# A change to a kernel

A Trainium2 kernel in Tile. Each change is traced through the code before it is run; then its result is given, and at the end why.

## The inputs

From the reference program:

~~~python
kernel_name = 'mk_metaformer_d2_conv_nchw128_0a6681'
~~~

The reference program's inputs, by name, type and shape:

~~~text
x: float32 [2, 128, 64, 64]
L0_conv_b1_offw: float32 [2, 128, 1, 1]
L0_conv_b1_offb: float32 [2]
L0_conv_b1_modw: float32 [1, 128, 1, 1]
L0_conv_b1_modb: float32 [1]
L0_conv_b1_regw: float32 [256, 128, 1, 1]
L0_conv_b1_gng: float32 [256]
L0_conv_b1_gnb: float32 [256]
L0_conv_b2_offw: float32 [2, 128, 1, 1]
L0_conv_b2_offb: float32 [2]
L0_conv_b2_modw: float32 [1, 128, 1, 1]
L0_conv_b2_modb: float32 [1]
L0_conv_b2_regw: float32 [256, 128, 1, 1]
L0_conv_b2_gng: float32 [256]
L0_conv_b2_gnb: float32 [256]
L0_conv_b3_offw: float32 [18, 128, 3, 3]
L0_conv_b3_offb: float32 [18]
L0_conv_b3_modw: float32 [9, 128, 3, 3]
L0_conv_b3_modb: float32 [9]
L0_conv_b3_regw: float32 [256, 128, 3, 3]
L0_conv_b3_gng: float32 [256]
L0_conv_b3_gnb: float32 [256]
L0_conv_b4_offw: float32 [98, 128, 7, 7]
L0_conv_b4_offb: float32 [98]
L0_conv_b4_modw: float32 [49, 128, 7, 7]
L0_conv_b4_modb: float32 [49]
L0_conv_b4_regw: float32 [256, 128, 7, 7]
L0_conv_b4_gng: float32 [256]
L0_conv_b4_gnb: float32 [256]
L0_conv_pool_w: float32 [256, 128, 1, 1]
L0_conv_pool_gng: float32 [256]
L0_conv_pool_gnb: float32 [256]
L0_conv_fuse_w: float32 [128, 1280, 1, 1]
L0_conv_fuse_gng: float32 [128]
L0_conv_fuse_gnb: float32 [128]
L0_ffn_router_w: float32 [128, 8]
L0_ffn_router_b: float32 [8]
L0_ffn_expert_w: float32 [8, 128, 128]
L0_ffn_expert_b: float32 [8, 128]
L1_conv_in_proj_w: float32 [512, 128]
L1_conv_dwconv_w: float32 [512, 1, 5, 5]
L1_conv_conv1d_w: float32 [256, 1, 4]
L1_conv_conv1d_b: float32 [256]
L1_conv_x_proj_w: float32 [40, 256]
L1_conv_dt_proj_w: float32 [256, 8]
L1_conv_dt_proj_b: float32 [256]
L1_conv_A_log: float32 [256, 16]
L1_conv_D: float32 [256]
L1_conv_out_proj_w: float32 [128, 256]
L1_conv_ca_fc1_w: float32 [16, 256]
L1_conv_ca_fc2_w: float32 [256, 16]
L1_conv_sa_conv_w: float32 [1, 2, 7]
L1_ffn_gate_w: float32 [64, 128]
L1_ffn_gate_b: float32 [64]
L1_ffn_weight1: float32 [64, 129, 512]
L1_ffn_weight2: float32 [64, 513, 128]
~~~

## The kernel

This version passes the check below. Parts that the changes do not touch are left out, as marked.

~~~python
import functools
from collections import deque
from contextlib import ExitStack
from itertools import chain
import concourse.bass as bass
import concourse.tile as tile
from concourse import mybir
from concourse._compat import with_exitstack
F32 = mybir.dt.float32
I32 = mybir.dt.int32
AF = mybir.ActivationFunctionType
ALU = mybir.AluOpType
AX = mybir.AxisListType
# ... lines 14 to 16 left out
P = 128
B = 2
C = 128
H = W = 64
N = H * W
NT = N // P
GT = 4
OT = 2
# ... lines 25 to 27 left out
NG = NT // GT
BRANCH = [(1, 0), (1, 0), (3, 1), (7, 3)]
TAPS = [(j, ky, kx, p) for j, (k, p) in enumerate(BRANCH) for ky in range(k) for kx in range(k)]
NTAP = len(TAPS)
FIRST = [0, 1, 2, 11]
NO = 3 * NTAP
TW = H + 3
E0 = 8
E1 = 64
HID = 512
DS = 16
LC = 512
# ... lines 40 to 46 left out
XR, XC = 14, 35
# ... lines 48 to 55 left out
class Env:
    def __init__(self, tc, ctx, d):
        self.tc, self.nc, self.d = tc, tc.nc, d
        cp = ctx.enter_context(tc.tile_pool(name="const", bufs=1))
        nc = self.nc
        self.ident = cp.tile([P, P], F32, name="ident")
# ... lines 62 to 66 left out
        self.zero = cp.tile([P, 512], F32, name="zero")
# ... lines 68 to 74 left out
def token_norm_gen(env, pool, tag, src, dst, eps):
    nc = env.nc
    st = pool.tile([P, GT, 6], F32, name=tag + "_st", tag=tag + "_st")
# ... lines 78 to 89 left out
    for _ in token_norm_gen(*args):
# ... lines 91 to 94 left out
def group_coefs_gen(env, pool, pp, mv, gamma, beta, gm, k, eps, tag):
# ... lines 96 to 98 left out
    ps = pp.tile([P, 2, k], F32, name=tag + "_ps", tag="m")
    nc.vector.tensor_copy(m, mv[:, :, 0])
    nc.tensor.matmul(ps[:, 0, :], gm, m, start=True, stop=True)
    for _ in range(4):
# ... lines 103 to 108 left out
    for _ in range(4):
# ... lines 110 to 119 left out
        self.todo = deque()
# ... lines 121 to 132 left out
def mixed(gens, n):
    todo, live = deque(gens), deque()
    while todo or live:
        if todo and len(live) < n:
            live.append(todo.popleft())
        gen = live.popleft()
        try:
            weight = next(gen)
            live.append(gen)
            yield weight
        except StopIteration:
            pass
def paced(gens, every, most, units):
    todo, live, last, since = deque(gens), deque(), None, every
    while todo or live:
        if todo and (since >= every or not live) and len(live) < most:
            last, since = todo.popleft(), 0
# ... lines 150 to 159 left out
    for _ in mixed(gens, n):
        pass
class L0Conv:
    def __init__(self, env, ctx):
        tc, nc, d = env.tc, env.nc, env.d
        self.env = env
        pool = lambda name, bufs, **kw: ctx.enter_context(tc.tile_pool(name=name, bufs=bufs, **kw))
        wp = pool("l0w", 1)
        self.dp = pool("l0d", 1, space=DRAM)
# ... lines 169 to 180 left out
    def open_offsets(self, pool):
# ... lines 182 to 187 left out
        self.xd = wp.tile([P, 3, XR, XC], F32, name="xd")
# ... lines 189 to 192 left out
        self.sp = pool("l0n", 1)
        self.op = pool("l0o", 1)
    def load_weights(self):
# ... lines 196 to 204 left out
        for r, at in ((0, 0), (2, 26)):
            src = d["wout"][:, at : at + 14, :].rearrange("p (y x) o -> p y x o", y=2)
# ... lines 207 to 210 left out
        base, row = d["c_base"], OT * 2 * NTAP
        for il in range(4):
            own = self.base[il * 32 : (il + 1) * 32]
            at = base.offset + (il % 2) * 2 * NTAP
            load(own[:, 0:2, :], bass.AP(base.tensor, at, [[0, 32], [W * row, 2], [1, NTAP]]))
            at = base.offset + NTAP
# ... lines 217 to 240 left out
        self.env.nc.sync.dma_start(out=self.regw[c], in_=self.env.d["regw"][:, c * CH : (c + 1) * CH, :])
    def zero_table(self, b):
# ... lines 243 to 245 left out
        for y in (0, TW - 2):
            to = flat[y * P * n : (y + 2) * P * n].rearrange("(t p n) -> p t n", t=2, p=P)
            nc.sync.dma_start(out=to, in_=z[:, :n].unsqueeze(1).to_broadcast([P, 2, n]))
        yield
        to = bass.AP(flat.tensor, flat.offset + (2 * TW - 2) * 4 * C, [[TW * 4 * C, H], [4 * C, 4], [1, 4 * C]])
# ... lines 251 to 258 left out
        yield from mixed([self.norm_group(b, g, self.sp, pp, tag, slack=2) for g in range(NG)], 2)
        yield from self.norm_end(b)
    def norm_group(self, b, g, sp, pp, tag, xc=None, xn=None, slack=0):
        env, nc = self.env, self.env.nc
        tab = self.table[b].rearrange("(y x) e -> y x e", x=TW)
        xp = self.xp[b]
        if xc is None:
            xc = sp.tile([P, 512], F32, name=f"xc{g % 2}")
# ... lines 267 to 274 left out
        for _ in range(2 + slack):
# ... lines 276 to 279 left out
        at = self.padc[g % 2][:, :, 3 : 3 + W]
        nc.scalar.copy(at, pb.rearrange("p j (y x) -> p (j y) x", x=W))
        for dy in range(2):
            for dx in range(2):
                q = 2 * dy + dx
                to = tab[2 - dy : 2 - dy + H, 2 - dx : 2 - dx + W, q * C : (q + 1) * C]
                to = to.rearrange("(t two) x c -> two x t c", two=2)
# ... lines 287 to 291 left out
        for _ in range(2 + slack):
# ... lines 293 to 302 left out
    def offset_stream(self, runs, ahead=None):
        nc = self.env.nc
        arith = iter(())
        todo = deque()
        def piece():
            nonlocal arith
            if todo:
                wait, fs = todo[0]
                if wait:
                    todo[0] = wait - 1, fs
# ... lines 313 to 321 left out
        for b, g, dst in runs:
# ... lines 323 to 359 left out
        for _ in arith:
# ... lines 361 to 364 left out
        self.env.nc.sync.dma_start(out=stage, in_=self.xp[b][:, y0 : y0 + XR, :])
# ... lines 366 to 373 left out
    def down(self):
        nc, xd = self.env.nc, self.xd
# ... lines 376 to 380 left out
    def windows(self, name):
# ... lines 382 to 386 left out
        if a == "o":
            src = view(self.xd, k * XR * XC + XC, [(1, n), (2 * XC, r), (1, 32)])
        else:
            src = view(self.yd0 if a == "d" else self.yd1, k * r * XC, [(1, n), (XC, r), (1, 32)])
        self.env.nc.scalar.copy(t, src)
        return t
    def products(self, po, name, wins):
# ... lines 394 to 397 left out
        def weights(u, v):
            if u in MID and v in MID:
                return self.wc[:, MID.index(u), MID.index(v), :]
            if u in MID:
                return self.wb[:, MID.index(u), NOT_MID.index(v), :]
            return self.wa[:, NOT_MID.index(u), (NOT_MID + MID).index(v), :]
        one = (3, "23")
# ... lines 405 to 407 left out
        todo = []
        for i, (m, n, u, v) in enumerate(taps):
            r = rank(u, v)
            at = 33 if r == 0 else 6 if r == 1 and i else 0
# ... lines 412 to 422 left out
    def combine(self, fill, po, run, g, idx, w4, store):
        nc = self.env.nc
        two = lambda ap: ap.unsqueeze(1).to_broadcast([P, 2, NO])
        add = lambda out, x, y: nc.vector.tensor_tensor(out, x, y, ALU.add)
        one = lambda i: po[:, i, :]
# ... lines 428 to 433 left out
        def first():
            run["to"] = self.op.tile([P, OT, NO], F32, name="to")
# ... lines 436 to 450 left out
    def corners(self, y0, py, raw, idx, w4, store):
        nc, sp = self.env.nc, self.op
        yxm = sp.tile([P, 3, OT, NTAP], F32, name="yxm")
        for i, (k, _) in enumerate(BRANCH):
            o, n = 3 * FIRST[i], k * k
            for s in range(3):
                src = raw[:, :, o + s * n : o + (s + 1) * n]
                dst = yxm[:, s, :, FIRST[i] : FIRST[i] + n]
# ... lines 459 to 467 left out
        pos = yxm[:, 0:2, :, :].rearrange("p s j t -> p (s j t)")
# ... lines 469 to 489 left out
        row = sp.tile([P, n], F32, name="row")
# ... lines 491 to 514 left out
    def run(self, build, after):
        env, tc, nc = self.env, self.env.tc, self.env.nc
        pools = lambda ctx: lambda name, bufs, **kw: ctx.enter_context(tc.tile_pool(name=name, bufs=bufs, **kw))
        with ExitStack() as ctx:
# ... lines 519 to 532 left out
            with (
                tc.tile_pool(name="nrm", bufs=3) as sp,
                tc.tile_pool(name="nrmp", bufs=4, space=PSUM) as pp,
            ):
                xs = []
# ... lines 538 to 546 left out
                own = lambda g: xn[:, g % GT, :].rearrange("p (j c) -> p j c", c=C)
# ... lines 548 to 593 left out
            side = ctx.enter_context(tc.tile_pool(name="l0ps", bufs=2, space=PSUM))
# ... lines 595 to 614 left out
    def sample(self, b, g, idx, w4, conv, rest, pace, after):
        env, nc = self.env, self.env.nc
# ... lines 617 to 632 left out
        for br, (k, _) in enumerate(BRANCH):
            for t in range(FIRST[br], FIRST[br] + k * k):
# ... lines 635 to 651 left out
                st = self.stp.tile([P, 512], F32, name="st", bufs=3)
# ... lines 653 to 663 left out
    def product(self, b, g, br, t, st):
        nc = self.env.nc
        self.made[b] += 1
        first, last = t == FIRST[br], t == FIRST[br] + BRANCH[br][0] ** 2 - 1
        if first:
            self.out = [self.p_o.tile([P, 512], F32, name="out") for _ in range(2)]
        for half in range(2):
# ... lines 671 to 687 left out
    def finish(self, b, cp, fp, sp, pp, cs):
        env, nc, d = self.env, self.env.nc, self.env.d
        stats, xm = self.stats[b], self.xm[b]
        ps = lambda shape, name: pp.tile(shape, F32, name=name, tag="m")
# ... lines 692 to 704 left out
        for half in range(2):
# ... lines 706 to 716 left out
        for half in range(2):
# ... lines 718 to 730 left out
        for _ in range(3):
            yield
        held = deque()
        for g in range(nk):
# ... lines 735 to 752 left out
            held.append(functools.partial(nc.vector.bn_stats, fst[:, g, :], fa[:, :cs]))
        for _ in range(2):
            for _ in range(4):
                yield
            held.popleft()()
# ... lines 758 to 765 left out
    def residual(self, b, g, keep, xc, sp):
        nc, cut = self.env.nc, slice(g * 512, (g + 1) * 512)
        nc.sync.dma_start(out=xc, in_=self.env.d["x"][b, :, cut])
        fa = sp.tile([P, 512], F32, name="fa", tag="t", bufs=4)
        nc.sync.dma_start(out=fa, in_=self.fd[b][:, cut])
        for _ in range(3):
# ... lines 772 to 775 left out
        for py in range(2):
            nat = view(xc, py * W, [(2 * W, 4), (2, 32), (1, 2)])
            nc.vector.tensor_tensor(nat, view(fa, py * 256, [(32, 4), (1, 32), (P, 2)]), nat, ALU.add)
        yield
class L0Ffn:
    def __init__(self, env, dp, wp, gp):
        nc, d = env.nc, env.d
        self.env, self.dp, self.gp, self.used = env, dp, gp, 0
# ... lines 784 to 793 left out
    def take(self):
        while self.used > 1:
# ... lines 796 to 799 left out
    def group(self, b, g, residual, norm, x2, sp, pp):
        env, nc = self.env, self.env.nc
        bank = lambda shape, name: pp.tile(shape, F32, name=name, tag="m")
        row = lambda name: sp.tile([P, GT, C], F32, name=name, tag="t", bufs=4)
        xc = sp.tile([P, 512], F32, name="xc", bufs=4)
        yield from residual(b, g, xc, sp)
        yield from self.take()
        pt = bank([P, GT, P], "pt")
        transpose4(nc, env.ident, pt, [xc[:, j * P : (j + 1) * P] for j in range(GT)])
        yield
        xt = row("xt")
        nc.scalar.copy(xt, pt)
# ... lines 812 to 815 left out
        pb = bank([P, GT, P], "pb")
        transpose4(nc, env.ident, pb, [xt[:, j, :] for j in range(GT)])
        yield
        xnt = sp.tile([P, GT, P], F32, name="xnt")
        nc.scalar.copy(xnt, pb)
# ... lines 821 to 823 left out
        pl = bank([P, GT, E0], "pl")
# ... lines 825 to 829 left out
        nc.vector.tensor_tensor(lg, pl, self.rb.unsqueeze(1).to_broadcast([P, GT, E0]), ALU.add)
        self.give()
        s1 = sp.tile([P, GT], F32, name="s1")
        nc.vector.tensor_reduce(s1, lg, AX.X, ALU.max)
        nc.vector.tensor_tensor(lg, lg, s1.unsqueeze(2).to_broadcast([P, GT, E0]), ALU.subtract)
# ... lines 835 to 837 left out
        nc.vector.tensor_reduce(s1, lg, AX.X, ALU.add)
        nc.vector.reciprocal(s1, s1)
        nc.vector.tensor_tensor(lg, lg, s1.unsqueeze(2).to_broadcast([P, GT, E0]), ALU.mult)
        mine = lg.unsqueeze(3).to_broadcast(big)
        other = lg.unsqueeze(2).to_broadcast(big)
        gt = sp.tile(big, F32, name="gt")
        eq = sp.tile(big, F32, name="eq")
        nc.vector.tensor_tensor(gt, other, mine, ALU.is_gt)
        yield
        nc.vector.tensor_tensor(eq, other, mine, ALU.is_equal)
        nc.vector.tensor_tensor(eq, eq, self.tri.unsqueeze(1).to_broadcast(big), ALU.mult)
        nc.vector.tensor_tensor(gt, gt, eq, ALU.add)
        rank = sp.tile([P, GT, E0], F32, name="rank")
        nc.vector.tensor_reduce(rank, gt, AX.X, ALU.add)
# ... lines 852 to 854 left out
        nc.vector.tensor_reduce(s1, gate, AX.X, ALU.add)
        nc.vector.reciprocal(s1, s1)
        nc.vector.tensor_tensor(gate, gate, s1.unsqueeze(2).to_broadcast([P, GT, E0]), ALU.mult)
        yield
        yield from self.take()
        pg = bank([E0, GT, P], "pg")
        for j in range(GT):
            nc.tensor.transpose(pg[:, j, :], gate[:, j, :], env.ident)
        yield
        gtr = sp.tile([E0, 512], F32, name="gtr")
        nc.scalar.copy(gtr, pg.rearrange("e j t -> e (j t)"))
        self.give()
        gd = self.dp.tile([E0, 512], F32, name=f"gd{b}_{g}", tag=f"gd{b}_{g}")
        nc.scalar.dma_start(out=gd, in_=gtr)
        for _ in range(2):
# ... lines 870 to 872 left out
        for _ in range(3):
# ... lines 874 to 881 left out
        for e in range(0, h if not self.gp else 0, 2):
            two = flat.unsqueeze(1).to_broadcast([P, 2, 512])
            nc.vector.tensor_tensor(gb[:, e : e + 2, :], gb[:, e : e + 2, :], two, ALU.mult)
            yield
        yield from self.take()
        po = bank([P, 512], "po")
# ... lines 888 to 894 left out
        nc.vector.tensor_tensor(xc, xc, po, ALU.add)
# ... lines 896 to 898 left out
        pq = bank([P, GT, P], "pq")
        transpose4(nc, env.ident, pq, [xc[:, j * P : (j + 1) * P] for j in range(GT)])
        yield
        xo = row("xo")
        nc.scalar.copy(xo, pq)
        self.give()
        nc.sync.dma_start(out=x2[:, g * GT : (g + 1) * GT, :], in_=xo)
        yield
        yield from norm(b, xo, row("hn"), g, sp, bank, self)
PH, PW = 8, 6
KP = (PH + 4) * (PW + 4)
# ... lines 910 to 947 stand in the diff
        def load(name, shape, src=None):
            t = wp.tile(shape, F32, name="w_" + name)
            nc.sync.dma_start(out=t, in_=d[name] if src is None else src)
            return t
        self.c1w = load("conv1d_w", [P, 2, 4])
        self.c1b = load("conv1d_b", [P, 2])
        self.xpw = load("x_proj_w", [P, 2, 40])
        self.dtb = load("dt_proj_b", [P, 2])
        self.A = load("A_log", [P, 2, DS])
        self.D = load("D", [P, 2])
        self.fc1 = load("ca_fc1_w", [P, 2, 16])
        self.fc2 = load("ca_fc2_w", [16, 256])
        self.saw = load("sa_conv_w", [14, 1])
        yield
        self.sqb = wp.tile([P, len(SQUARES)], F32, name="sqb")
        for i, (_, t, _) in enumerate(SQUARES):
# ... lines 964 to 977 stand in the diff
            yield
    def borders(self, b, hp):
        hs = self.hs[b] = hp.tile([P, NJ, H + 4, PW + 4], F32, name="hs")
        for j in range(NJ):
            self.env.nc.vector.memset(hs[:, j, :, :], 0.0)
            if j % 4 == 3:
                yield
        yield
    def convs(self, b, sp, pp):
        env, nc, d = self.env, self.env.nc, self.env.d
        bank = lambda shape, name: pp.tile(shape, F32, name=name, tag="m")
        held = deque()
        def later(*todo):
            held.append(todo)
            if len(held) > 2:
                for f in held.popleft():
                    f()
        def last():
            while held:
                for f in held.popleft():
                    f()
# ... lines 999 to 1064 stand in the diff
        yield from banks.take()
        pb = bank([P, GT, P], "pb")
        transpose4(nc, env.ident, pb, [hn[:, j, :] for j in range(GT)])
        yield
        pb = pb.rearrange("p j (y x) -> p (j y) x", x=W)
        rows = slice(2 + 8 * g, 10 + 8 * g)
        nc.scalar.copy(
            hs[:, 1:NJ, rows, 0:PW].rearrange("p j y x -> p y j x"),
            pb[:, :, 4:W].rearrange("p y (j x) -> p y j x", x=PW),
        )
        nc.scalar.copy(hs[:, 0, rows, 2:PW], pb[:, :, 0:4])
        banks.give()
        nc.scalar.copy(hs[:, 0 : NJ - 1, rows, PW : PW + 4], hs[:, 1:NJ, rows, 0:4])
        yield
# ... lines 1079 to 1094 stand in the diff
            nc.vector.tensor_reduce(amp[:, half, 0:1], st[:, half, 0, :], AX.X, ALU.add)
            nc.vector.tensor_reduce(amp[:, half, 1:2], st[:, half, 1, :], AX.X, ALU.max)
            nc.vector.tensor_scalar(amp[:, half, 0:1], amp[:, half, 0:1], 1.0 / N, None, ALU.mult)
        yield
        p1 = bank([16, 2], "p1")
        for half in range(2):
            nc.tensor.matmul(p1, self.fc1[:, half, :], amp[:, half, :], start=half == 0, stop=half == 1)
        r1, r2 = one([16, 2], "r1"), one([16, 2], "r2")
        nc.scalar.activation(r1, p1, AF.Sigmoid)
        nc.vector.tensor_tensor(r2, r1, p1, ALU.mult)
        yield
        p2 = bank([P, 2, 2], "p2")
        for half in range(2):
            nc.tensor.matmul(p2[:, half, :], self.fc2[:, half * P : (half + 1) * P], r2, start=True, stop=True)
        ca = one([P, 2], "ca")
        nc.vector.tensor_reduce(ca, p2, AX.X, ALU.add)
        nc.scalar.activation(ca, ca, AF.Sigmoid)
        nc.vector.tensor_tensor(self.w1[b], self.c1w, ca.unsqueeze(2).to_broadcast([P, 2, 4]), ALU.mult)
        yield
    def position_attention(self, b, zst, sp, bank):
        nc = self.env.nc
        zz = sp.tile([NPATCH, 2, NPOS], F32, name="zz", bufs=1)
        for s, op in enumerate((ALU.add, ALU.max)):
            nc.vector.tensor_reduce(zz[:, s, :], zst[:, s, :, :].rearrange("p o s -> p s o"), AX.X, op)
        nc.vector.tensor_scalar(zz[:, 0, :], zz[:, 0, :], 1.0 / 256, None, ALU.mult)
        yield
        att = self.att[b]
        last = W - PW * (NJ - 1)
        for s in range(2):
            img = att[s, 3 : 3 + N].rearrange("(i y x) -> i y x", y=PH, x=W)
            for i in range(NI):
                src = zz[NJ * i : NJ * (i + 1), s, :].rearrange("p (y x) -> p y x", x=PW)
                nc.sync.dma_start(
# ... lines 1128 to 1135 stand in the diff
    def position_weights(self, b, g, sp, bank):
        nc, att = self.env.nc, self.att[b]
        sh = sp.tile([14, 512], F32, name="sh14", tag="io", bufs=3)
        for s in range(2):
            nc.sync.dma_start(
                out=sh[7 * s : 7 * s + 7, :],
                in_=bass.AP(att.tensor, att.offset + s * (N + 6) + g * 512, [[1, 7], [1, 512]]),
            )
        yield
        yield
        pa = bank([1, 512], "pa")
        nc.tensor.matmul(pa, self.saw, sh, start=True, stop=True)
        row = sp.tile([1, 512], F32, name="row", tag="io", bufs=3)
        nc.scalar.activation(row, pa, AF.Sigmoid)
        nc.sync.dma_start(out=self.sad[b][:, g * 512 : (g + 1) * 512], in_=row)
        yield
    def prepare(self, b, k, sp, pp, res):
# ... lines 1153 to 1170 stand in the diff
        tap = [wk("tap0"), wk("tap1")]
        w1 = lambda half, t: self.w1[b][:, half, t : t + 1]
        for h in halves:
            bias = self.c1b[:, h : h + 1]
            nc.scalar.activation(xs[:, h, :], xc[:, h, 0:LC], AF.Identity, scale=w1(h, 0), bias=bias)
            nc.scalar.mul(tap[h][:, 0, :], xc[:, h, 1 : 1 + LC], w1(h, 1))
            yield
        for t in range(2):
            for h in halves:
                nc.gpsimd.tensor_tensor(xs[:, h, :], xs[:, h, :], tap[h][:, t, :], ALU.add)
                if t == 0:
                    nc.scalar.mul(tap[h][:, 1, :], xc[:, h, 2 : 2 + LC], w1(h, 2))
                yield
        for h in halves:
            nc.gpsimd.tensor_tensor(zz[:, h, :], zz[:, h, :], sa, ALU.mult)
            yield
            u = xs[:, h, :]
            nc.vector.scalar_tensor_tensor(u, xc[:, h, 3 : 3 + LC], w1(h, 3), u, ALU.mult, ALU.add)
        yield from gap(2)
        s1, s2 = wk("sg1"), wk("sg2")
        nc.scalar.activation(s1, xs, AF.Sigmoid)
        nc.scalar.activation(s2, zz, AF.Sigmoid)
        yield from gap(2)
        for h in halves:
            nc.gpsimd.tensor_tensor(xs[:, h, :], xs[:, h, :], s1[:, h, :], ALU.mult)
            yield
        yield
        px = bank([40, LC], "px")
# ... lines 1199 to 1205 stand in the diff
            nc.sync.dma_start(out=bc[:, s, :], in_=xd[8 + s * DS : 8 + (s + 1) * DS, :])
        res.update(bc=bc)
        yield
        v = wk("v")
        pd = []
        for h in halves:
            pd.append(bank([P, LC], "pd"))
            nc.tensor.matmul(pd[h], self.dtw[:, h * P : (h + 1) * P], xd[0:8, :], start=True, stop=True)
            nc.gpsimd.tensor_tensor(zz[:, h, :], zz[:, h, :], s2[:, h, :], ALU.mult)
            yield
        for h in halves:
            nc.scalar.activation(v[:, h, :], pd[h], AF.Identity, bias=self.dtb[:, h : h + 1])
            yield
        e, q = wk("e"), wk("q")
        nc.scalar.activation(e, v, AF.Abs)
        nc.scalar.activation(e, e, AF.Exp, scale=-1.0)
        yield from gap(3)
# ... lines 1223 to 1242 stand in the diff
        res.update(xs=xs, zz=zz, dl=dl, du=du)
    def scan(self, sp, ps, pp, rest, ahead):
        env, nc = self.env, self.env.nc
        states = [sp.tile([P, 2, DS], F32, name=f"state{b}", bufs=1) for b in range(B)]
        for state in states:
            nc.vector.memset(state, 0.0)
        dg = sp.tile([P, 2, P], F32, name="dg", bufs=1)
        for h in range(2):
            nc.vector.tensor_scalar(dg[:, h, :], env.ident, self.D[:, h : h + 1], None, ALU.mult)
        NK = N // LC
# ... lines 1253 to 1256 left out
        for _ in gen:
# ... lines 1258 to 1260 left out
        def drive(u):
            if u < len(units):
                k, n, half = units[u]
                dbs[u] = sp.tile([P, LC], F32, name="db", bufs=AHEAD + 1)
                nc.gpsimd.tensor_tensor(dbs[u], pieces[k]["du"][:, half, :], bcb[u // 2][:, 0, :], ALU.mult)
        def decay(u):
            if u < len(units):
                k, n, half = units[u]
                das[u] = ps.tile([P, LC], F32, name="da", bufs=3)
                dl = pieces[k]["dl"][:, half, :]
                nc.scalar.activation(das[u], dl, AF.Exp, scale=self.A[:, half, n : n + 1])
        def fetch(i):
            for i in range(len(bcb), i + 1):
# ... lines 1274 to 1276 left out
                bcb[i] = sp.tile([P, 2, LC], F32, name="bcb", bufs=BCB)
                nc.sync.dma_start(out=bcb[i], in_=pieces[k]["bc"][n].partition_broadcast(P))
        adds, py = deque(), {}
        def add(k, half, by, what, first, last):
            if first:
                py[k, half] = ps.tile([P, LC], F32, name=f"py{half}", tag=f"py{half}", bufs=1)
            nc.tensor.matmul(py[k, half], by, what, start=first, stop=last)
        def project(k):
            return self.project(k // NK, k % NK, [py.pop((k, h)) for h in range(2)], pieces[k]["zz"], sp, pp)
# ... lines 1286 to 1291 left out
        for u, (k, n, half) in enumerate(units):
            now, i, state = pieces[k], u // 2, states[k // NK]
            if k and n == 1 and half == 0:
                side.todo.appendleft(project(k - 1))
            last = n == DS - 2 and half == 0
            if last and k == NK - 1:
                rest.drain()
            if k + 1 < B * NK and k + 1 not in pieces and (k != NK - 1 or not rest.todo):
# ... lines 1300 to 1305 left out
            s = das.pop(u)
            nc.vector.tensor_tensor_scan(s, s, dbs.pop(u), state[:, half, n : n + 1], ALU.mult, ALU.add)
            if last:
# ... lines 1309 to 1311 left out
            if keep:
                nc.scalar.copy(*keep)
            decay(u + 2)
            sc = sp.tile([P, LC], F32, name="sc", bufs=6)
            nc.vector.tensor_tensor(sc, s, bc[:, 1, :], ALU.mult)
            keep = state[:, half, n : n + 1], s[:, LC - 1 : LC]
            if n == 0 and half == 0:
                adds.extend((u + 3, k, h, dg[:, h, :], now["xs"][:, h, :], True, False) for h in range(2))
            adds.append((u + 2, k, half, env.ident, sc, False, n == DS - 1))
            while adds and adds[0][0] <= u:
                add(*adds.popleft()[1:])
            for _ in range(2 if rest.todo or k != NK - 1 else 4):
                side.step()
            credit += 1
            while credit > 0 and rest.todo:
                credit -= rest.step()
        while adds:
            add(*adds.popleft()[1:])
        for _ in project(B * NK - 1):
            pass
    def project(self, b, k, py, ys, sp, pp):
# ... lines 1333 to 1335 left out
        for half in range(2):
            y = ys[:, half, :]
            nc.vector.tensor_tensor(y, y, py[half], ALU.mult)
# ... lines 1339 to 1356 left out
    def run(self, after, ahead):
        tc = self.env.tc
        with (
            tc.tile_pool(name="scs", bufs=2) as sp,
            tc.tile_pool(name="scp", bufs=2, space=PSUM) as ps,
            tc.tile_pool(name="scm", bufs=3, space=PSUM) as pp,
        ):
# ... lines 1364 to 1369 left out
            self.scan(sp, ps, pp, rest, ahead)
EC = 4
EQ = 16
NHC = HID // P
EARLY = 9
LATE = 4
class L1Ffn:
    def __init__(self, env, ctx):
        self.env, self.ctx = env, ctx
        self.early, self.w1 = None, []
    def fetch(self, pool):
        c = len(self.w1)
        w1 = pool.tile([P, EC, HID], F32, name="wt")
        src = self.env.d["weight1"][c * EC : (c + 1) * EC, 0:C, :].rearrange("e p h -> p e h")
        self.env.nc.sync.dma_start(out=w1, in_=src)
        self.w1.append(w1)
# ... lines 1386 to 1390 left out
    def run(self, x3, out):
        tc, nc, d = self.env.tc, self.env.nc, self.env.d
        env = self.env
        with ExitStack() as ctx:
            wp = ctx.enter_context(tc.tile_pool(name="f1w", bufs=1))
            late = ctx.enter_context(tc.tile_pool(name="f1y", bufs=LATE))
            G = wp.tile([P, N], F32, name="G")
# ... lines 1398 to 1404 left out
            hp = ctx.enter_context(tc.tile_pool(name="f1h", bufs=1))
# ... lines 1406 to 1415 left out
            with (
                tc.tile_pool(name="f1o", bufs=3) as sp,
                tc.tile_pool(name="f1op", bufs=4, space=PSUM) as pp,
# ... lines 1419 to 1432 left out
    def gate(self, x3, G, s1, pd, late):
        env, tc, nc, d = self.env, self.env.tc, self.env.nc, self.env.d
        with (
            tc.tile_pool(name="f1r", bufs=1) as rp,
            tc.tile_pool(name="f1s", bufs=2) as sp,
            tc.tile_pool(name="f1p", bufs=2, space=PSUM) as pp,
        ):
# ... lines 1440 to 1457 left out
            for g in range(NG):
                pl = pp.tile([P, 512], F32, name="pl")
                for b in range(B):
                    dst = xn[:, g * GT : (g + 1) * GT, b, :]
# ... lines 1462 to 1500 left out
            for b in range(B):
                own = slice(b * E1, (b + 1) * E1)
                nc.vector.tensor_copy(rows[own, :], pw[own, b, :])
            nc.tensor.transpose(pd, rows, env.ident)
    def experts(self, hp, pd, ob, w2b, late, then):
        env, tc, nc, d = self.env, self.env.tc, self.env.nc, self.env.d
        K = E1 // EQ
        R = P // EQ
        own = hp.tile([P, E1, P], F32, name="own")
# ... lines 1510 to 1519 left out
        for q in range(K):
            for c in range(NHC):
                to = view(pick, (q * NHC + c) * P + q * EQ, [(E1, B), (1, EQ)])
                nc.gpsimd.tensor_copy(to, view(env.ident, c * B, [(1, B), (R, EQ)]))
        for q in range(K):
            for b in range(B):
                to = view(own, q * EQ * P + b, [(P + R, EQ)])
                nc.vector.tensor_copy(to, pd[:, b * E1 + q * EQ : b * E1 + (q + 1) * EQ])
        with (
            tc.tile_pool(name="f1b", bufs=2) as bp,
            tc.tile_pool(name="f1hp", bufs=2, space=PSUM) as pp,
            tc.tile_pool(name="f1op1", bufs=1, space=PSUM) as po,
        ):
            w2 = {}
            def load(c):
                pool = self.early if c < EARLY else late
                w2[c] = pool.tile([P, EC, NHC, C], F32, name="wt")
                src = d["weight2"][c * EC : (c + 1) * EC, 0:HID, :].rearrange("e (p h) o -> p e h o", h=NHC)
# ... lines 1538 to 1540 left out
            for q in range(K):
# ... lines 1542 to 1547 left out
                hs = bp.tile([P, HID], F32, name="hs")
# ... lines 1549 to 1553 left out
                to = view(own, q * EQ * P, [(P + R, EQ), (B, NHC), (1, B)])
# ... lines 1555 to 1581 left out
def metaformer_kernel(ctx: ExitStack, tc: tile.TileContext, d: dict, out: bass.AP):
    env = Env(tc, ctx, d)
    dp = ctx.enter_context(tc.tile_pool(name="x", bufs=1, space=DRAM))
# ... lines 1585 to 1587 left out
    last = L1Ffn(env, ctx)
    with tc.manual_schedule(engines={ET.PE, ET.DVE, ET.Activation, ET.Pool, ET.SP}), ExitStack() as l0:
        mixer = L1Conv(env, dp, keep, x2, x3)
        def after(b, pp):
            first = b == 0
            with tc.tile_pool(name=f"hp{b}", bufs=1) as hp:
                with tc.tile_pool(name=f"fin{b}", bufs=1) as sp:
# ... lines 1595 to 1597 left out
                with tc.tile_pool(name=f"f0w{b}", bufs=1) as wp, tc.tile_pool(name=f"f0s{b}", bufs=2) as sp:
# ... lines 1599 to 1601 left out
                with tc.tile_pool(name=f"cv{b}", bufs=2) as sp:
# ... lines 1603 to 1607 left out
def _layout(i):
# ... lines 1609 to 1612 left out
    for j, (k, _) in enumerate(BRANCH):
# ... lines 1614 to 1625 left out
    halves = lambda v: v.reshape(2, P).T
# ... lines 1627 to 1655 left out
    part = np.arange(P)
    d["c_ident"] = np.eye(P, dtype=np.float32)
    for n in (16, 8):
        same = part[:, None] // n == part[None, :] // n
        d[f"c_gm{n}"] = same.astype(np.float32) / n
    base = np.empty((P, OT, 2, NTAP), np.float32)
    for t, (_, ky, kx, pad) in enumerate(TAPS):
# ... lines 1663 to 1683 left out
~~~

## The check

Each version is built for the chip and then run in the instruction-level simulator with its race detector on. The run must end, and the outputs must be finite and agree with the reference within bounds. A version can fail by a data race, a semaphore race, a deadlock, NaN or inf, wrong values, a read of memory that it has not written, or a refusal by the build. The simulator fills memory that was never written with NaN and refuses most reads of bytes that still belong to an earlier tile. Tile gives a tile its slot at its first write; tiles of one tag take their slots in the order in which the code first writes them, while other ready work may be reordered; a deadlock over slots is found when the kernel is built.

## Change 1, to the kernel above

~~~diff
--- before.py
+++ after.py
@@ -910,38 +910,40 @@
 NI, NJ = H // PH, (W + PW - 1) // PW
 NPATCH = NI * NJ
 NPOS = PH * PW
-CG = 64
+CG = 128
+YG = 64
+TG = 32
+ORDER = [2, 3, 0, 1]
 SMALL = 0.11
-TB = 1
 AHEAD = 3
 BCB = 5
 def view(ap, offset, dims):
     return bass.AP(ap.tensor, ap.offset + offset, [list(ap.ap[0])] + [list(x) for x in dims])
 def position_matrices(env, pos):
     nc, w = env.nc, env.d["dwconv_w"]
-    n = KP * NPOS * CG
+    n = KP * NPOS * TG
     flat = pos.rearrange("o p s c -> o p (s c)")
-    for o in range(512 // CG):
-        for at in range(0, NPOS * CG, 512):
+    for o in range(512 // TG):
+        for at in range(0, NPOS * TG, 512):
             nc.sync.dma_start(out=flat[o, :, at : at + 512], in_=env.zero[:KP, :512])
-            if at % 1024:
-                yield
+        yield
     for t in range(25):
         dy, dx = divmod(t, 5)
-        for o in range(512 // CG):
+        for o in range(512 // TG):
             to = bass.AP(
                 pos.tensor,
-                pos.offset + o * n + (dy * (PW + 4) + dx) * NPOS * CG,
-                [[((PW + 4) * NPOS + PW) * CG, PH], [(NPOS + 1) * CG, PW], [1, CG]],
+                pos.offset + o * n + (dy * (PW + 4) + dx) * NPOS * TG,
+                [[((PW + 4) * NPOS + PW) * TG, PH], [(NPOS + 1) * TG, PW], [1, TG]],
             )
-            src = w[t : t + 1, o * CG : (o + 1) * CG].unsqueeze(1).to_broadcast([1, PW, CG])
-            nc.sync.dma_start(out=to, in_=src.to_broadcast([PH, PW, CG]))
-            yield
+            src = w[t : t + 1, o * TG : (o + 1) * TG].unsqueeze(1).to_broadcast([1, PW, TG])
+            nc.sync.dma_start(out=to, in_=src.to_broadcast([PH, PW, TG]))
+            if o % 2:
+                yield
 class L1Conv:
     def __init__(self, env, dp, wp, x2, x3):
         nc, d = env.nc, env.d
         self.env, self.dp, self.x2, self.x3 = env, dp, x2, x3
-        self.pos = dp.tile([512 // CG, KP, NPOS, CG], F32, name="pos")
+        self.pos = dp.tile([512 // TG, KP, NPOS, TG], F32, name="pos")
         self.wp, self.hs = wp, {}
     def constants(self):
         nc, d, wp = self.env.nc, self.env.d, self.wp
@@ -964,14 +966,12 @@
             nc.vector.memset(self.sqb[:, i : i + 1], t)
         nc.scalar.activation(self.A, self.A, AF.Exp)
         nc.vector.tensor_scalar(self.A, self.A, -1.0, None, ALU.mult)
-        self.xsd = [self.dp.tile([256, 3 + N], F32, name=f"xsd{b}", tag=f"xsd{b}") for b in range(B)]
+        self.xsd = [self.dp.tile([256, N], F32, name=f"xsd{b}", tag=f"xsd{b}") for b in range(B)]
         self.zsd = [self.dp.tile([256, N], F32, name=f"zsd{b}", tag=f"zsd{b}") for b in range(B)]
         self.att = [self.dp.tile([2, N + 6], F32, name=f"att{b}", tag=f"att{b}") for b in range(B)]
         self.sad = [self.dp.tile([1, N], F32, name=f"sad{b}", tag=f"sad{b}") for b in range(B)]
         self.w1 = [wp.tile([P, 2, 4], F32, name=f"w1_{b}") for b in range(B)]
         for b in range(B):
-            for h in range(2):
-                nc.sync.dma_start(out=self.xsd[b][h * P : (h + 1) * P, 0:3], in_=self.env.zero[:, 0:3])
             for s in range(2):
                 nc.sync.dma_start(out=self.att[b][s : s + 1, 0:3], in_=self.env.zero[0:1, 0:3])
                 nc.sync.dma_start(out=self.att[b][s : s + 1, N + 3 :], in_=self.env.zero[0:1, 0:3])
@@ -999,66 +999,100 @@
                 yield 0.3
             yield
         copy = lambda out, in_: functools.partial(nc.scalar.copy, out, in_)
-        ipw = sp.tile([P, 512], F32, name="ipw", bufs=1)
-        nc.sync.dma_start(out=ipw, in_=d["in_proj_w"])
-        hs = self.hs[b]
-        yield
-        yg = CG if b == 0 else 2 * CG
-        zst = sp.tile([NPATCH, 2, 256 // yg, NPOS], F32, name="zst", bufs=1)
-        for o in range(512 // CG):
-            ch = o * CG % yg
-            if ch == 0:
-                Y = sp.tile([NPATCH, NPOS, yg], F32, name="Y", bufs=1)
-            tm = sp.tile([KP, NPOS, CG], F32, name="tm", bufs=TB)
-            nc.sync.dma_start(out=tm, in_=self.pos[o])
+        hs, own, tm, beside = self.hs[b], {}, {}, deque()
+        halves = [o * CG // TG + q for o in ORDER for q in range(CG // TG)]
+        def weights(i):
+            if i < len(ORDER):
+                o = ORDER[i]
+                own[o] = sp.tile([P, CG], F32, name="ipw", bufs=1)
+                nc.sync.dma_start(out=own[o], in_=d["in_proj_w"][:, o * CG : (o + 1) * CG])
+        def matrices():
+            if halves:
+                q = halves.pop(0)
+                tm[q] = sp.tile([KP, NPOS, TG], F32, name="tm", bufs=2)
+                nc.sync.dma_start(out=tm[q], in_=self.pos[q])
+        def other():
+            for _ in range(2):
+                if beside:
+                    try:
+                        yield next(beside[0])
+                    except StopIteration:
+                        beside.popleft()
+        weights(0)
+        for _ in range(2):
+            matrices()
+        yield 0.5
+        zst = sp.tile([NPATCH, 2, 256 // YG, NPOS], F32, name="zst", bufs=1)
+        st = sp.tile([P, 2, 2, NG], F32, name="st8", bufs=1)
+        for at, o in enumerate(ORDER):
             X = sp.tile([KP, CG, NPATCH], F32, name="X", bufs=1)
-            own = ipw[:, o * CG : (o + 1) * CG]
-            for p0 in range(0, NPATCH, 8):
-                ps = bank([KP, 8, CG], "ps1")
-                for k in range(8):
+            for p0 in range(0, NPATCH, 4):
+                ps = bank([KP, 4, CG], "ps1")
+                for k in range(4):
                     i, j = divmod(p0 + k, NJ)
                     patch = hs[:, j, PH * i : PH * i + PH + 4, :].rearrange("p y x -> p (y x)")
-                    nc.tensor.matmul(ps[:, k, :], patch, own, start=True, stop=True)
-                later(copy(X[:, :, p0 : p0 + 8], ps.rearrange("p k c -> p c k")))
-                yield 0.65
+                    nc.tensor.matmul(ps[:, k, :], patch, own[o], start=True, stop=True)
+                later(copy(X[:, :, p0 : p0 + 4], ps.rearrange("p k c -> p c k")))
+                yield 0.45
+                yield from other()
             yield from last()
-            for c0 in range(0, CG, 8):
-                ps = bank([NPATCH, 8, NPOS], "ps2")
-                for c in range(8):
-                    nc.tensor.matmul(
-                        ps[:, c, :], X[:, c0 + c, :], tm[:, :, c0 + c], start=True, stop=True
-                    )
-                later(copy(Y[:, :, ch + c0 : ch + c0 + 8], ps.rearrange("p c s -> p s c")))
-                yield 0.45
-            yield from last()
-            if ch + CG < yg:
-                continue
-            x_half = o < 4
-            for py in range(PH):
-                img = sp.tile([yg, NI, W], F32, name="img", tag="io", bufs=3)
-                at = (o + 1) * CG % 256 or 256
-                ch = slice(at - yg, at)
-                dst = self.xsd[b][ch, 3:] if x_half else self.zsd[b][ch, :]
-                dst = dst.rearrange("c (i y x) -> c y i x", y=PH, x=W)[:, py, :, :]
-                for x0, nx in ((0, 4), (4, 2)):
-                    ps = bank([yg, nx, NPATCH], "ps3")
-                    for x in range(nx):
-                        nc.tensor.transpose(ps[:, x, :], Y[:, py * PW + x0 + x, :], env.ident[:NPATCH, :NPATCH])
-                    nj = NJ if x0 + nx <= W - PW * (NJ - 1) else NJ - 1
-                    to = view(img, x0, [(W, NI), (PW, nj), (1, nx)])
-                    todo = [copy(to, ps.rearrange("p x (i j) -> p i j x", j=NJ)[:, :, 0:nj, :])]
-                    if x0:
-                        todo.append(functools.partial(nc.sync.dma_start, out=dst, in_=img))
-                    later(*todo)
-                    if x0 or b == B - 1:
+            for part in range(CG // YG):
+                Y = sp.tile([NPATCH, NPOS // 2, 2, YG], F32, name="Y", bufs=1)
+                YS = Y.rearrange("p s h c -> p h s c")
+                ch = part * YG
+                for c0 in range(0, YG, 8):
+                    ps = bank([NPATCH, 8, NPOS], "ps2")
+                    t = tm[(o * CG + ch + c0) // TG]
+                    for c in range(8):
+                        nc.tensor.matmul(
+                            ps[:, c, :], X[:, ch + c0 + c, :], t[:, :, c0 % TG + c], start=True, stop=True
+                        )
+                    later(copy(YS[:, :, :, c0 : c0 + 8], ps.rearrange("p c (h s) -> p h s c", h=2)))
+                    if c0 == 48:
+                        matrices()
+                    yield 0.45
+                    yield from other()
+                yield from last()
+                while beside:
+                    yield from other()
+                x_half = o < 2
+                lo = (o * CG + ch) % 256
+                dst = self.xsd[b] if x_half else self.zsd[b]
+                dst = dst[lo : lo + YG, :].rearrange("c (i y x) -> c y i x", y=PH, x=W)
+                for py in range(PH // 2):
+                    img = sp.tile([P, NI, W], F32, name="img", tag="io", bufs=3)
+                    for x0, nx in ((0, 4), (4, 2)):
+                        ps = bank([P, nx, NPATCH], "ps3")
+                        for x in range(nx):
+                            two = Y[:, py * PW + x0 + x, :, :].rearrange("p h c -> p (h c)")
+                            nc.tensor.transpose(ps[:, x, :], two, env.ident[:NPATCH, :NPATCH])
+                        nj = NJ if x0 + nx <= W - PW * (NJ - 1) else NJ - 1
+                        to = view(img, x0, [(W, NI), (PW, nj), (1, nx)])
+                        todo = [copy(to, ps.rearrange("p x (i j) -> p i j x", j=NJ)[:, :, 0:nj, :])]
+                        if x0:
+                            for h in range(2):
+                                row = dst[:, py + h * PH // 2, :, :]
+                                todo.append(functools.partial(nc.sync.dma_start, out=row, in_=img[h * YG : (h + 1) * YG]))
+                        later(*todo)
                         yield 0.45
-            yield from last()
-            if not x_half:
-                nc.vector.tensor_reduce(zst[:, 0, (o - 4) * CG // yg, :], Y, AX.X, ALU.add)
+                    if py == 1:
+                        matrices()
+                        if part == 0:
+                            weights(at + 1)
+                yield from last()
+                if not x_half:
+                    n = lo // YG
+                    zs = zst[:, :, n, :].rearrange("p k (h s) -> p k s h", h=2)
+                    nc.vector.tensor_reduce(zs[:, 0, :, :], Y, AX.X, ALU.add)
+                    yield
+                    nc.vector.tensor_reduce(zs[:, 1, :, :], Y, AX.X, ALU.max)
                 yield
-                nc.vector.tensor_reduce(zst[:, 1, (o - 4) * CG // yg, :], Y, AX.X, ALU.max)
-            yield
-        yield from mixed([self.position_attention(b, zst, sp, bank), self.channel_attention(b, sp, bank)], 2)
+            if at == 1:
+                beside.append(self.position_attention(b, zst, sp, bank))
+            if at == 2:
+                beside.append(mixed([self.channel_stats(b, 0, g, st, sp) for g in range(NG)], 2))
+        yield from mixed([self.channel_stats(b, 1, g, st, sp) for g in range(NG)], 3)
+        yield from self.channel_attention(b, st, sp, bank)
     def norm(self, b, x, hn, g, sp, bank, banks):
         env, nc, hs = self.env, self.env.nc, self.hs[b]
         yield from token_norm_gen(env, sp, "n2", x, hn, 1e-6)
@@ -1079,16 +1113,14 @@
     def channel_stats(self, b, half, g, st, sp):
         nc = self.env.nc
         xs = sp.tile([P, 512], F32, name="xst", tag="io", bufs=3)
-        nc.sync.dma_start(out=xs, in_=self.xsd[b][half * P : (half + 1) * P, 3 + g * 512 : 3 + (g + 1) * 512])
+        nc.sync.dma_start(out=xs, in_=self.xsd[b][half * P : (half + 1) * P, g * 512 : (g + 1) * 512])
         for _ in range(3):
             yield
         nc.vector.tensor_reduce(st[:, half, 0, g : g + 1], xs, AX.X, ALU.add)
         nc.vector.tensor_reduce(st[:, half, 1, g : g + 1], xs, AX.X, ALU.max)
         yield
-    def channel_attention(self, b, sp, bank):
+    def channel_attention(self, b, st, sp, bank):
         nc = self.env.nc
-        st = sp.tile([P, 2, 2, NG], F32, name="st8", bufs=1)
-        yield from mixed([self.channel_stats(b, h, g, st, sp) for h in range(2) for g in range(NG)], 2)
         one = lambda shape, name: sp.tile(shape, F32, name=name, bufs=1)
         amp = one([P, 2, 2], "amp")
         for half in range(2):
@@ -1128,8 +1160,7 @@
                     out=img[i, :, 0 : W - last].rearrange("y (j x) -> j y x", x=PW), in_=src[0 : NJ - 1, :, :]
                 )
                 nc.sync.dma_start(out=img[i, :, W - last :].unsqueeze(0), in_=src[NJ - 1 : NJ, :, 0:last])
-                if i % 2:
-                    yield
+                yield
         for _ in range(6):
             yield 0.25
         yield from mixed([self.position_weights(b, g, sp, bank) for g in range(NG)], 3)
@@ -1153,18 +1184,21 @@
         env, nc = self.env, self.env.nc
         l0 = k * LC
         bank = lambda shape, name: pp.tile(shape, F32, name=name, tag="m")
-        wk = lambda name: sp.tile([P, 2, LC], F32, name=name, tag="wk", bufs=5)
+        wk = lambda name: sp.tile([P, 2, LC], F32, name=name, tag="wk", bufs=3)
         xc = sp.tile([P, 2, LC + 3], F32, name="xc", bufs=1)
-        nc.sync.dma_start(
-            out=xc, in_=self.xsd[b].rearrange("(h p) l -> p h l", p=P)[:, :, l0 : l0 + LC + 3]
-        )
+        xsd = self.xsd[b].rearrange("(h p) l -> p h l", p=P)
+        if k:
+            nc.sync.dma_start(out=xc, in_=xsd[:, :, l0 - 3 : l0 + LC])
+        else:
+            nc.gpsimd.memset(xc[:, :, 0:3], 0.0)
+            nc.sync.dma_start(out=xc[:, :, 3:], in_=xsd[:, :, 0:LC])
         def gap(n):
             for _ in range(n):
                 yield
         yield from gap(6)
         zz = sp.tile([P, 2, LC], F32, name="zc")
         nc.sync.dma_start(out=zz, in_=self.zsd[b].rearrange("(h p) l -> p h l", p=P)[:, :, l0 : l0 + LC])
-        sa = sp.tile([P, LC], F32, name="sab", bufs=1)
+        sa = sp.tile([P, LC], F32, name="sab", tag="one", bufs=1)
         nc.sync.dma_start(out=sa, in_=self.sad[b][0, l0 : l0 + LC].partition_broadcast(P))
         halves = range(2)
         xs = sp.tile([P, 2, LC], F32, name="xs", bufs=1)
@@ -1199,7 +1233,7 @@
         for h in halves:
             nc.tensor.matmul(px, self.xpw[:, h, :], xs[:, h, :], start=h == 0, stop=h == 1)
         yield from gap(2)
-        xd = sp.tile([40, LC], F32, name="xd", bufs=1)
+        xd = sp.tile([40, LC], F32, name="xd", tag="one", bufs=1)
         nc.scalar.copy(xd, px)
         bc = self.dp.tile([DS, 2, LC], F32, name=f"bc{b}_{k}", tag=f"bc{b}_{k}")
         for s in range(2):
@@ -1223,20 +1257,19 @@
         nc.vector.tensor_scalar(q, e, LINEAR[0], LINEAR[1], ALU.mult, ALU.add)
         yield
         nc.vector.tensor_tensor(q, q, e, ALU.mult)
-        ts = []
+        dl = sp.tile([P, 2, LC], F32, name="delta")
+        du = sp.tile([P, 2, LC], F32, name="du")
+        ts = [dl, du] * 2
         for i, (sc, _, add) in enumerate(SQUARES):
-            ts.append(wk("t"))
             nc.scalar.activation(ts[i], e, AF.Square, bias=self.sqb[:, i : i + 1], scale=sc)
             yield
             if i:
                 nc.vector.scalar_tensor_tensor(q, ts[i - 1], SQUARES[i - 1][2], q, ALU.add, ALU.mult)
         yield
         nc.vector.scalar_tensor_tensor(q, ts[-1], SQUARES[-1][2], q, ALU.add, ALU.mult)
-        dl = sp.tile([P, 2, LC], F32, name="delta")
         yield
         nc.vector.scalar_tensor_tensor(dl, v, 0.0, q, ALU.max, ALU.add)
         yield from gap(2)
-        du = sp.tile([P, 2, LC], F32, name="du")
         for h in halves:
             nc.gpsimd.tensor_tensor(du[:, h, :], dl[:, h, :], xs[:, h, :], ALU.mult)
             yield
~~~

### Trace

**1. The hunks, in order.**
- Constants: CG 64→128; YG=64, TG=32 and ORDER are new; TB goes.
- `position_matrices` and `self.pos`: blocks of TG channels, now [16, 120, 48, 32].
- `constants`: `xsd` loses its 3 leading columns and the zero DMAs into them.
- `convs`: `ipw`, `tm`, `X`, `Y`, `zst`, `st8`, `img` reshaped. PSUM tag "m" is used in the same way. A `beside` queue interleaves attention with the products.
- `channel_stats`, `channel_attention`: no offset of 3; `st` is passed in.
- `position_attention`: one yield per `i`.
- `prepare`: `wk` 5→3 buffers, `xc` edge by memset, `sab` and `xd` share tag "one", `ts` lives in `dl`/`du`.

**2. Position matrices.** NPOS\*TG = 1536, three pieces of 512, 16 blocks. Block size is KP\*NPOS\*TG, the same `n` as the offset uses. The steps `((PW+4)*NPOS+PW)*TG` and `(NPOS+1)*TG` keep the old form. Block 15 reads `w[..., 480:512]`. In bounds.

**3. `xsd` without padding.** For k = 0, `nc.gpsimd.memset(xc[:, :, 0:3], 0.0)` writes the edge and the DMA fills `xc[:, :, 3:]`, 512 columns. For k = 1 the read is 509:1024, 515 columns. For k = 7 it is 3581:4096, within N. GpSimd may write SBUF. Every byte of `xc` has a writer.

**4. `tm` slots.** `halves` = 8..15, 0..7. Blocks 8 and 9 are loaded first. In the first part `tm[(256+c0)//32]` is block 8 for c0 = 0..24 and block 9 for 32..56. At c0 = 48 `matrices()` loads 10 into block 8's slot, last read at c0 = 24. At py = 1 block 11 takes block 9's slot, after c0 = 56. Part 1 uses 10 and 11 and loads 12 and 13. The last part uses 6 and 7, and `if halves` ends the loading. `weights(at + 1)` comes in part 0 after the 22 X blocks, so the single `ipw` slot has no later reader.

**5. `Y`, `img`, `zst`.** `Y` is [88, 24, 2, 64] with s = h\*24 + s'. A transpose of `Y[:, py*6+x0+x]` puts h\*64 + c on 128 partitions, and the store sends half h to row `py + h*4`: correct for PH = 8. The PSUM tile [128, 4, 88] is 1408 bytes, within one bank; `ps1` is 4\*128\*4 = 2048 bytes, exactly a bank; `ps2` is 8\*48\*4 = 1536. ORDER puts z (o = 2, 3) first, so n = 0..3 of `zst` are written before `position_attention` is queued at `at == 1`. Half 0 of x is stored before its statistics are queued at `at == 2`.

**6. `prepare`.** Three `wk` slots: tap0, tap1, sg1, then sg2 over tap0, v over tap1, e over sg1, q over sg2. Each predecessor's last reader is earlier: the `xs*s1` multiply precedes `e`, and `zz*s2` precedes `q`. `sab` is last read before `px`, and `xd` is first written after it. `ts = [dl, du] * 2` has each slot read at i before it is rewritten at i+1; `ts[-1]` is the last result if SQUARES has four entries. SQUARES is left out.

**7. SBUF space.** `X` grows from 22528 to 45056 bytes, `ipw` shrinks by 1536. For b = 1, `Y` shrinks by 12288, `zst` grows by 768, and the scan pool shrinks by 8192 + 2048: a net 768 bytes less. For b = 0 the growth is about 21 KB beside layer 0 pools whose lines are left out; no total can be formed.

**8. What does `other()` do while `held` is not empty?** `later` runs the oldest copy only when `len(held) > 2`. So after block i the copies of blocks i-1 and i are not yet issued, and both PSUM tiles are occupied. Then `yield from other()` advances `position_attention` up to two steps. Previously `yield from last()` emptied `held` before any attention ran; that separation is gone.

The attention takes 1 + 16 + 6 = 23 yields, then three `position_weights` each yield twice. Their matmuls come around step 30, near block 15 of 22 in the X loop of `at = 2`. There:

`pa = bank([1, 512], "pa")`
`nc.tensor.matmul(pa, self.saw, sh, ...)`
`nc.scalar.activation(row, pa, AF.Sigmoid)`

All in one step, with no yield between. `bank` uses tag "m", the same tag as `ps1`.

**9. Two slots.** `tc.manual_schedule` names PE and Activation, so each keeps the code's order. ScalarE's queue is strict FIFO according to the Trainium skill's PSUM page. The PSUM pool opened for layer 0's side work is `side = ... name="l0ps", bufs=2`, and `take` in `L0Ffn`, `while self.used > 1`, limits its users to two banks, which fits that pool. The line that hands the pool to `after(0, pp)` is left out; the printed lines show no other candidate.

With two slots, ps1 of blocks i-1 and i hold both. PE: the pa matmul waits for a slot. The slot is released by copy(i-1) on ScalarE. ScalarE: the Sigmoid of pa stands before copy(i-1), which is issued only by the next block's `later`. Sigmoid waits for pa, pa waits for copy(i-1), copy(i-1) waits behind Sigmoid. A cycle.

**10. Three slots, for b = 1.** `scm` has `bufs=3`. The two held tiles leave one slot, so pa alone fits. But `prepare` shares the tag: `px` is multiplied, then `yield from gap(2)` comes before `nc.scalar.copy(xd, px)`. If pa falls in that gap, all three slots wait for ScalarE copies issued later, the same cycle. Whether the steps meet depends on left-out pacing.

**11. Tag "io".** Do img and sh/row tiles block each other likewise? `while beside: yield from other()` empties the queue before the img stage, after `last()`. Closed.

**12. Weighing.** The arithmetic, the `tm` rotation and the sharing in `prepare` hold. The cycle of step 9 follows from program order alone if batch 0's attention uses the two-slot pool; step 10 is a second chance of it. SBUF space for b = 0 remains open. The forecast is a deadlock over PSUM slots, found at the build.

Verdict before the run: it deadlocks (chance of passing: 27 in 100).

### Result

The version deadlocked.

~~~text
DeadlockException: Deadlock detected!
Tile pa_28090 (needed by I-28091, InstMatmult from kernel.py::1178) is waiting for a slot of tag 'm' of pool 'l0ps' (bufs=2); all of that tag's slots are held by ps1_28021, ps1_28057.
Tile v_28268 (needed by I-28271, InstDMACopy from kernel.py::609) is waiting for a slot of tag 'v' (without tag= or offset=, a tile's tag is its name) of pool 'l0v' (bufs=6); all of that tag's slots are held by v_28063, v_28098, v_28129, v_28160, v_28195, v_28231.
If the tiles on a line above must be live at the same time, raise bufs= for their tag or give some of them another tag.
  line 1713, in kernel: with _tile.TileContext(nc) as tc:
~~~

## Trying a fix

Step 9 found it: `pa_28090`, needed by matmul I-28091, waits for tag 'm' of `l0ps` (bufs=2), whose slots `ps1_28021` and `ps1_28057` hold. Their copies remain in `held` when `other()` runs. The six `v` tiles of `l0v` are likely a consequence. `other()` must issue those copies first.

~~~diff
--- before.py
+++ after.py
@@ -1015,4 +1015,7 @@
             for _ in range(2):
                 if beside:
+                    while held:
+                        for f in held.popleft():
+                            f()
                     try:
                         yield next(beside[0])
~~~

Before each attention step both `ps1` or `ps2` copies now stand ahead of the Sigmoid on ScalarE, so `pa` can take one of two slots. Batch 1 has all three slots apart from those of `prepare` and `project`, as before the change. `while beside` goes through `other()` and is covered too. The patch adds no tile and no yield. Risks remain in the unprinted SBUF total and in a `SQUARES` length other than four. Chance of passing: 77 in 100.

The patched version passed the check.

The run confirms that the patch removes the deadlock, but shows nothing for a chip, where it was not run. It cures the fault with more order than needed: one older copy would have freed a slot, and steps without `pa`, `channel_stats` among them, need none. The deferral of copies beside attention is given up; interleaving stays. The forecast's slots of `project` rest partly on left-out lines.

## Why change 1 failed

A tile may be requested while all slots of its tag are held only if the instruction that frees a slot does not stand, in its engine's order, behind anything that waits, directly or through another engine, for the new tile. The build's report and the code give this; the Trainium skill's PSUM page adds that ScalarE's queue is strict FIFO. Before the change, `yield from last()` emptied `held` before any attention ran.

On a chip. The build stops while the instructions are being ordered, so no program exists and nothing reaches a chip.

The trace in hindsight. The forecast before the change was right. Steps 8 and 9 decided it: two copies withheld, `pa` and its Sigmoid issued in one step, two slots. One loose count is step 8's "around step 30, near block 15". With `mixed` at 3, the first `pa` comes at the 4th step after the 23 yields, so step 27, in the `other()` call after block 14. Step 1 also lists `st8` as reshaped: its shape is unchanged, and it only moves from `channel_attention` to `convs`. Its remark that tag "m" is used in the same way holds for the tag and the pools, but not for which tiles are live together, as step 8 shows.

Step 9 rested on a left-out line for the pool given to batch 0; the message settles it. Step 10's cycle in the three-slot pool is not shown by the failing run. In the patched version `held` is empty when `pa` is requested, so `px` alone, or the two `pd` tiles of `prepare`, which step 10 does not name, would still leave a slot; what `project` takes is left out. The open space doubt of step 7 is answered by the patched version, which leaves those tiles alone and passed.

To carry over. When a change interleaves a generator into a loop that defers its PSUM copies, count the tiles whose copies are still unissued at that point. If they fill the tag, alone or with other tiles of it whose release also stands behind that tile's reader in that engine's order, a new tile whose reader enters the same engine before those copies closes a cycle where `tc.manual_schedule` keeps that engine in the code's order.
